# A change to a kernel

A Trainium2 kernel in raw Bass. Each change is traced through the code before it is run; then its result is given, and at the end why.

## The inputs

From the reference program:

~~~python
kernel_name = 'mk_metaformer_d1_conv_nchw128_r2_27ddea'
_drawn_inputs = setup_inputs
def setup_inputs(seed: int=0):
    np.random.seed(seed)
    _w = jnp.asarray
    def _rec_inputs():
        import jax
        import jax.numpy as jnp
        _gk = jax.random.key(seed)
        x = -7.109e-05 + 0.9999 * jax.random.normal(jax.random.fold_in(_gk, 1), (8, 64, 128, 128), jnp.float32)
        return x
    x = _rec_inputs()
    def _L0_conv_setup():
        import jax, jax.numpy as jnp
        import numpy as np
        C = 64
        GROUPS = 8
        EPS = 1e-05
        key = jax.random.key(seed)
        ks = jax.random.split(key, 7)
        x = jax.random.normal(ks[0], (8, C, 128, 128), dtype=jnp.float32)
        gn_w = jax.random.normal(ks[1], (C,), dtype=jnp.float32) * 0.02 + 1.0
        gn_b = jax.random.normal(ks[2], (C,), dtype=jnp.float32) * 0.02
        w1 = jax.random.normal(ks[3], (C, C), dtype=jnp.float32) * (1.0 / np.sqrt(C))
        b1 = jax.random.normal(ks[4], (C,), dtype=jnp.float32) * 0.02
        w2 = jax.random.normal(ks[5], (C, C), dtype=jnp.float32) * (1.0 / np.sqrt(C))
        b2 = jax.random.normal(ks[6], (C,), dtype=jnp.float32) * 0.02
        return {'x': x, 'gn_w': gn_w, 'gn_b': gn_b, 'w1': w1, 'b1': b1, 'w2': w2, 'b2': b2}
    _L0_conv_all = _L0_conv_setup()
    _L0_conv_in = {k: v for k, v in _L0_conv_all.items() if k in ('gn_w', 'gn_b', 'w1', 'b1', 'w2', 'b2')}
    del _L0_conv_all
    def _L0_ffn_setup():
        import jax, jax.numpy as jnp
        import numpy as np
        B, S, D, E, H, O, K = (256, 1024, 64, 32, 256, 64, 8)
        key = jax.random.key(seed)
        k0, k1, k2, k3 = jax.random.split(key, 4)
        x = jax.random.normal(k0, (B, S, D), dtype=jnp.float32)
        gate_w = jax.random.normal(k1, (E, D), dtype=jnp.float32) * (1.0 / np.sqrt(D))
        gate_b = jnp.zeros((E,), dtype=jnp.float32)
        weight1 = jax.random.uniform(k2, (E, D + 1, H), dtype=jnp.float32, minval=-1.0, maxval=1.0) * (1.0 / np.sqrt(D + 1))
        weight2 = jax.random.uniform(k3, (E, H + 1, O), dtype=jnp.float32, minval=-1.0, maxval=1.0) * (1.0 / np.sqrt(H + 1))
        return {'x': x, 'gate_w': gate_w, 'gate_b': gate_b, 'weight1': weight1, 'weight2': weight2}
    _L0_ffn_all = _L0_ffn_setup()
    _L0_ffn_in = {k: v for k, v in _L0_ffn_all.items() if k in ('gate_w', 'gate_b', 'weight1', 'weight2')}
    del _L0_ffn_all
    return {'x': x, 'L0_conv_gn_w': _L0_conv_in['gn_w'], 'L0_conv_gn_b': _L0_conv_in['gn_b'], 'L0_conv_w1': _L0_conv_in['w1'], 'L0_conv_b1': _L0_conv_in['b1'], 'L0_conv_w2': _L0_conv_in['w2'], 'L0_conv_b2': _L0_conv_in['b2'], 'L0_ffn_gate_w': _L0_ffn_in['gate_w'], 'L0_ffn_gate_b': _L0_ffn_in['gate_b'], 'L0_ffn_weight1': _L0_ffn_in['weight1'], 'L0_ffn_weight2': _L0_ffn_in['weight2']}
def setup_inputs(seed=0):
    import zlib
    import numpy as np
    out = dict(_drawn_inputs(seed))
    spreads = {'L0_ffn_gate_b': (0.0, 0.8)}
    factors = {'L0_conv_gn_w': 7.238,
     'L0_conv_gn_b': 8.0,
     'L0_conv_b1': 21.524,
     'L0_conv_b2': 5.331,
     'L0_ffn_gate_w': 8.0,
     'L0_ffn_weight1': 8.0,
     'L0_ffn_weight2': 8.0}
    for name, (base, spread) in spreads.items():
        noise = np.random.default_rng([zlib.crc32(name.encode()), seed]).standard_normal(out[name].shape)
        drawn = base * np.exp(spread * noise) if base else spread * noise
        out[name] = jnp.asarray(drawn.astype(out[name].dtype))
    for name, factor in factors.items():
        out[name] = (out[name] * factor).astype(out[name].dtype)
    return out
~~~

## The kernel

This version passes the check below. Parts that the changes do not touch are left out, as marked.

~~~python
from contextlib import ExitStack
import concourse.bass as bass
from concourse import mybir
F32 = mybir.dt.float32
F32R = mybir.dt.float32r
U32 = mybir.dt.uint32
ALU = mybir.AluOpType
ACT = mybir.ActivationFunctionType
AX = mybir.AxisListType
P = 128
C = 64
HALVES = 2
NB = 8
PIX = 128 * 128
HW = PIX // HALVES
CH = 512
SUB = 256
NCH = HW // CH
GRP = 4
NG = NCH // GRP
NE = 32
K = 8
HID = 256
EPS_C = 1e-6
# ... lines 25 to 30 stand in the diff
MRG = 2 * CAND + PIECES
STEPS = NCH + 1
L_AT = {1: (0, 1), 2: (2, 3), 3: (4, 5), 8: (6, 7)}
C_AT = {s: tuple(range(GRP * (s - 4), GRP * (s - 3))) for s in range(4, 8)}
S_AT = {9: (0, 1), 10: (2, 3, 4, 5), 11: (6, 7, 8, 9), 12: (10, 11, 12, 13), 13: (14, 15)}
# ... lines 36 to 41 stand in the diff
    def of(t):
        return ([("L", k) for k in L_AT.get(t, ())] if tl else []) + \
               ([("C", k) for k in C_AT.get(t, ())] + [("S", k) for k in S_AT.get(t, ())] if p1 else [])
    return of(s), sum(len(of(t)) for t in range(s))
def spread_base(it):
    if isinstance(it, int):
        return (it + 1) * NSPREAD if it < 1 else 2 * NSPREAD + (NL + NSPREAD) * min(it - 1, 6) + NL * max(it - 7, 0)
    return 2 * NSPREAD + (NL + NSPREAD) * (it - 1)
def chunk_of(s):
    return GRP * (s % GRP) + s // GRP
# ... lines 52 to 58 stand in the diff
            return ctx.enter_context(nc.sbuf_tensor(name, shape, dt))
        def bank(name):
            return ctx.enter_context(nc.psum_tensor(name, [P, CH], F32))
        def sem(name):
            return ctx.enter_context(nc.semaphore(name))
        xs = [sb(f"xs{i}", [P, HW]) for i in range(2)]
        us = [sb(f"us{i}", [P, HW]) for i in range(2)]
        lg = [sb(f"lg{i}", [P, HW // 2]) for i in range(2)]
        hid = [sb(f"hid{i}", [P, CH]) for i in range(2)]
        tok = [sb(f"tok{i}", [P, HALVES, GRP, C]) for i in range(2)]
        sqc = sb("sqc", [P, GRP, CH])
        sqx = sb("sqx", [P, GRP, CH])
        junk = sb("junk", [P, 2, CH], mybir.dt.bfloat16)
        ident = sb("ident", [P, P])
# ... lines 73 to 75 left out
        gsel = sb("gsel", [P, P])
# ... lines 77 to 80 left out
        gbd = sb("gbd", [P, C])
        gcen = sb("gcen", [P, C])
        vecs = sb("vecs", [P, 4])
        gate_bias = sb("gate_bias", [NE, 1])
        ones = junk[:, 0, 0:2 * P].bitcast(F32)
        kmask = sb("kmask", [P, 4])
        esel = sb("esel", [P, NE])
# ... lines 88 to 94 left out
        lnv, y0, ta, tb = (sb(n, [P, SUB]) for n in ("lnv", "y0", "ta", "tb"))
# ... lines 96 to 120 left out
        pvt = sb("pvt", [P, 2 * GATHERS])
        offs = sb("offs", [P, 1])
        idxf = sb("idxf", [P, GATHERS])
# ... lines 124 to 136 stand in the diff
        lgp = pe_b[:, 0:SUB]
        mrg_p = st1[0:NE, 0:4 * MRG]
# ... lines 139 to 144 stand in the diff
        bc_filled, bc_used = sem("bc_filled"), sem("bc_used")
        sqc_done, sumsq_done = sem("sqc_done"), sem("sumsq_done")
        lnv_done, y0_ready, rstd_steps, rstd_ready = (sem(n) for n in ("lnv_done", "y0_ready", "rstd_steps", "rstd_ready"))
        usq_done, s_done = sem("usq_done"), sem("s_done")
        gn_steps, gnred_ready, gnps_done, gnv_ready = (sem(n) for n in ("gn_steps", "gnred_ready", "gnps_done", "gnv_ready"))
        gnln_done, gny_ready, gnbias_ready, w1n_ready = (sem(n) for n in ("gnln_done", "gny_ready", "gnbias_ready", "w1n_ready"))
        c_done, h_done, d_done, x1_done = (sem(n) for n in ("c_done", "h_done", "d_done", "x1_done"))
        e_done, lcopy_done, t_done, tok_done = (sem(n) for n in ("e_done", "lcopy_done", "t_done", "tok_done"))
        sqx_done, grp_done = sem("sqx_done"), sem("grp_done")
        stored = [sem(f"stored{i}") for i in range(2)]
        msq_done, var2_ready, ln2_done, y2_ready = (sem(n) for n in ("msq_done", "var2_ready", "ln2_done", "y2_ready"))
        tail_steps, rstd2_ready = sem("tail_steps"), sem("rstd2_ready")
# ... lines 157 to 173 stand in the diff
            j = chunk_of(s)
            return buf[:, CH * j:CH * (j + 1)]
        def piece(buf, i):
# ... lines 177 to 179 left out
        def wait(eng, s, value):
            if not isinstance(value, int) or value > 0:
                eng.wait_ge(s, value)
        def hold(eng, cell):
            eng.tensor_tensor(cell, second[:, 0:1], second[:, 0:1], ALU.mult)
        class Steps:
            def __init__(self, eng, s, base):
                self.eng, self.sem, self.base, self.n = eng, s, base, 0
# ... lines 188 to 196 left out
        def _(sp):
            def load(b, m, slot):
                for h in range(HALVES):
                    dst = xs[slot][C * h:C * h + C, :].rearrange("c (k q n) -> c k q n", k=GRP, q=NG)[:, :, m, :]
# ... lines 201 to 205 left out
            for vec, src in enumerate((gn_w, gn_b, b1, b2)):
                for h in range(HALVES):
                    sp.dma_start(vecs[C * h:C * h + C, vec:vec + 1], src.rearrange("(c a) -> c a", a=1)).then_inc(w_in, 16)
            sp.dma_start(gate_bias[:], gate_b.rearrange("(e a) -> e a", a=1)).then_inc(w_in, 16)
            sp.wait_ge(const_d, 1)
            for h in range(HALVES):
                r = slice(C * h, C * h + C)
                sp.dma_start(w1bd[r, r], w1T).then_inc(w_in, 16)
                sp.dma_start(w2bd[r, r], w2T).then_inc(w_in, 16)
                sp.dma_start(gbd[r, NE * h:NE * h + NE], gateT).then_inc(w_in, 16)
            for m in range(NG):
                load(1, m, 1)
            def iteration(it, par, loads):
# ... lines 219 to 226 stand in the diff
                        sp.wait_ge(grp_done, it * NG + m + 1)
                        load(it + 2, m, par)
            iteration(0, 0, True)
            with sp.Fori(0, 2) as i:
                iteration(2 * i + 1, 1, True)
                iteration(2 * i + 2, 0, True)
# ... lines 233 to 244 stand in the diff
            def sub_sum(dst, src, s, sub, start):
                c, q = s % GRP, 2 * (s // GRP) + sub
                col = CH * chunk_of(s) if src.shape[-1] == HW else CH * (s % GRP)
                return pe.matmul(dst[32 * c:32 * c + 32], stat_w[:, q, :], src[:, col + SUB * sub:col + SUB * sub + SUB],
                                 start=start, stop=True, skip_group_check=True)
            def sum_group(dst, src, m, first):
                for sub in range(2):
                    for c in range(GRP):
                        mm = sub_sum(dst, src, GRP * m + c, sub, first and m == 0 and sub == 0)
                return mm
            def spread_chunk(dst, stat, j):
                c = j // GRP
                for sub in range(2):
                    w = 2 * C * (2 * (j % GRP) + sub)
                    mm = pe.matmul(dst[:, SUB * sub:SUB * sub + SUB], spread[32 * c:32 * c + 32, w:w + 2 * C],
                                   stat[32 * c:32 * c + 32, :], start=True, stop=True)
                return mm
            def iteration(it, par, p1, p2, tl):
                b, n, t = it, it + 1, it - 1
                nxt = 1 - par
                def spread_stat(job, i, s):
                    kind, k = job
                    count = spread_base(it) + i
# ... lines 268 to 292 left out
                def logits_and_tokens(s):
                    pe.wait_ge(x1_done, NCH * b + s + 1)
                    wait(pe, lcopy_done, NCH * b + s)
                    col = CH * chunk_of(s)
                    for slot in range(2):
                        mm = pe.matmul(lgp[C * slot:C * slot + C], gcen[:],
                                       xs[par][:, col + SUB * slot:col + SUB * slot + SUB], start=True, stop=True)
                    mm.then_inc(e_done, 1)
                    wait(pe, tok_done, NCH * b + s)
                    for k in range(4):
                        mm = pe.transpose(pt[:, P * k:P * k + P], xs[par][:, col + k:col + CH:4], ident[:])
                    mm.then_inc(t_done, 1)
                for s in range(STEPS):
                    jobs, before = spreads(s, p1, tl)
# ... lines 307 to 311 left out
                    if tl and s == STEPS - 1:
                        pe.wait_ge(pv_ready, t + 1)
# ... lines 314 to 319 stand in the diff
                        spread_stat(*job)
                    if p2 and s >= 1:
                        logits_and_tokens(s - 1)
                    if p1 and s - 1 in C_AT:
                        m = s - 1 - min(C_AT)
                        pe.wait_ge(sqc_done, NCH * n + GRP * (m + 1))
                        sum_group(st1[:, SUB:2 * SUB], sqc[:].rearrange("p g n -> p (g n)"), m, True).then_inc(sumsq_done, 1)
# ... lines 327 to 330 left out
                    if p2 and (s > GRP and s % GRP == 1 or s == NCH):
                        m = NG - 1 if s == NCH else s // GRP - 1
                        pe.wait_ge(sqx_done, NCH * b + GRP * (m + 1))
                        sum_group(st2[:, SUB:2 * SUB], sqx[:].rearrange("p g n -> p (g n)"), m, False).then_inc(grp_done, 1)
                    if p1 and s in SUMX_AT:
# ... lines 336 to 339 left out
                        for m in SUMX_AT[s]:
                            pe.wait_ge(x_in[m], 32 * (n + 1))
                            mm = sum_group(st1[:, 0:SUB], xs[nxt][:], m, True)
                        if m == NG - 1:
                            mm.then_inc(sumx_done, 1)
                    if tl and s == MERGE_AT:
# ... lines 346 to 349 left out
                        for r in range(4):
                            mm = pe.matmul(mrg_p[:, MRG * r:MRG * r + MRG], ident[:, NE * r:NE * r + NE], cnd[:],
                                           start=True, stop=True)
                        mm.then_inc(mrg_done, 1)
                    if p1 and s == GN_AT + 1:
                        pe.wait_ge(gnred_ready, 2 * (n + 1))
                        pe.matmul(gn_p, gsel[:], gs[:], start=True, stop=True).then_inc(gnps_done, 1)
# ... lines 357 to 362 stand in the diff
            pe.wait_ge(const_v, CONST_V + 1)
            iteration(-1, 1, True, False, False)
            iteration(0, 0, True, True, False)
            with pe.Fori(0, 3) as i:
                iteration(2 * i + 1, 1, True, True, True)
# ... lines 368 to 409 stand in the diff
        def _(act):
            def rsqrt_start(v, ln, y, eps, ln_done, y_ready, count):
                nc.scalar.activation(ln, v, ACT.Ln, bias=eps).then_inc(ln_done, 1)
                act.wait_ge(ln_done, count)
                nc.scalar.activation(y, ln, ACT.Exp, scale=-0.5).then_inc(y_ready, 1)
            def token_rsqrt(part, b0, b1):
                act.wait_ge(rvar_ready, part + 1)
                n = slice(GATHERS * b0, GATHERS * b1)
                rsqrt_start(tr[:, 1, n], tr[:, 3, n], tr[:, 2, n], 0.0, rln_done, ry_ready, part + 1)
            def iteration(it, par, p1, p2, tl):
                b, n, t = it, it + 1, it - 1
                nxt = 1 - par
                def relu(b, par, s):
                    act.wait_ge(c_done, NCH * b + s + 1)
                    wait(act, d_done, NCH * b + s - 1)
# ... lines 425 to 438 left out
                for s in range(STEPS):
# ... lines 440 to 448 left out
                    if p2 and s >= 1:
# ... lines 450 to 454 left out
                        nc.scalar.activation(tok[(s - 1) % 2][:].rearrange("p h t c -> p t h c"),
                                             pt[:].rearrange("p (t h c) -> p t h c", t=4, h=2), ACT.Copy).then_inc(tok_done, 1)
                    squares(s, False)
                    if tl and s == 0:
                        act.wait_ge(grp_done, NG * (t + 1))
                        nc.scalar.activation(ta[:], st2[:, 0:SUB], ACT.Square).then_inc(msq_done, 1)
                        act.wait_ge(var2_ready, t + 1)
                        rsqrt_start(v2[:], ta[:], y2[:], 0.0, ln2_done, y2_ready, t + 1)
                    if p1 and s == RSTD_AT:
                        act.wait_ge(sumsq_done, NG * (n + 1))
                        act.wait_ge(const_v, CONST_V)
                        nc.scalar.activation(lnv[:], st1[:, SUB:2 * SUB], ACT.Ln, bias=gt[:, 10:11]).then_inc(lnv_done, 1)
                        act.wait_ge(lnv_done, n + 1)
                        nc.scalar.activation(y0[:], lnv[:], ACT.Exp, scale=-0.5).then_inc(y0_ready, 1)
                    if tl and s in EXP_AT:
                        i = EXP_AT[s]
# ... lines 471 to 478 stand in the diff
                        nc.scalar.activation(dexp[:], cval[:, 0:4 * CAND:K], ACT.Exp, bias=gbm[:, 1:2]).then_inc(tval_done, 1)
                    if p1 and s == GN_AT + 1:
# ... lines 481 to 485 left out
            with act.Fori(0, 3) as i:
                iteration(2 * i + 1, 1, True, True, True)
# ... lines 488 to 496 stand in the diff
                b, n, t = it, it + 1, it - 1
                nxt = 1 - par
                tail = Steps(dve, tail_steps, TAIL_STEPS * t if tl else 0)
                def pix(i):
                    return cnd[:, CAND + K * i:CAND + K * (i + 1)]
                def use_spread(job, i):
                    kind, k = job
                    dve.wait_ge(bc_filled, spread_base(it) + i + 1)
                    stat = bc[i % 2][:]
                    if kind == "L":
# ... lines 507 to 509 left out
                        ins = nc.vector.tensor_tensor(lt, lt, stat, ALU.mult)
                    elif kind == "C":
                        ins = nc.vector.tensor_tensor(chunk(us[nxt], k), chunk(xs[nxt], k), stat, ALU.subtract)
                    else:
                        ins = nc.vector.tensor_tensor_reduce(chunk(us[nxt], k), chunk(us[nxt], k), stat, 1.0, 0.0,
                                                             ALU.mult, ALU.add, gsum[:, k:k + 1])
                    ins.then_inc(bc_used, 1)
                for s in range(STEPS):
                    jobs, before = spreads(s, p1, tl)
# ... lines 519 to 548 left out
                    if tl and s == 0:
# ... lines 550 to 553 left out
                        nc.vector.scalar_tensor_tensor(out=rstd2_s[:], in0=hi[:].bitcast(F32), scalar=second[:], in1=tb[:],
                                                       op0=ALU.mult, op1=ALU.add).then_inc(rstd2_ready, 1)
                    if tl and s in MAX_AT:
                        i = MAX_AT[s]
                        dve.wait_ge(bc_used, spread_end(it, "L", 2 * i + 1, p1, tl))
                        hold(dve, spare[:, 0:1])
                        tail(nc.vector.max(cnd[:, K * i:K * i + K], piece(lg[nxt], i)))
                    if tl and s in FIND_AT:
                        i = FIND_AT[s]
                        hold(dve, spare[:, 0:1])
                        tail(nc.vector.max_index(top_i[:], cnd[:, K * i:K * i + K], piece(lg[nxt], i)))
                        tail(nc.vector.tensor_scalar(nmax[:, i:i + 1], cnd[:, K * i:K * i + 1], -1.0, None, ALU.mult))
                        tail(nc.vector.tensor_scalar(top_hi[:], top_i[:], 0xFFFFFF00, None, ALU.bitwise_and))
# ... lines 567 to 574 stand in the diff
                        tail(nc.vector.tensor_copy(cpix[:].rearrange("e (r k) -> e r k", r=4), m4[:, :, CAND:2 * CAND]))
                        tail(nc.vector.tensor_copy(csum[:].rearrange("e (r k) -> e r k", r=4), m4[:, :, 2 * CAND:]))
                        tail(nc.vector.tensor_copy(cval[:].rearrange("e (r k) -> e r k", r=4), m4[:, :, 0:CAND]))
# ... lines 578 to 584 left out
                    def pixels(half):
                        ks = slice(K // 2 * half, K // 2 * (half + 1))
                        onehot = onehots[p1]
                        shape = [NE, K // 2, 4 * CAND]
                        tail(nc.vector.tensor_tensor(onehot, iota[:].unsqueeze(1).broadcast_to(shape),
# ... lines 590 to 595 stand in the diff
                    if p1 and s == GN_AT + 1:
                        link = Steps(dve, gn_steps, GN_STEPS * n)
                        dve.wait_ge(usq_done, NCH * (n + 1))
                        nc.vector.tensor_reduce(gs[:, 1:2], gsq[:], AX.X, ALU.add).then_inc(gnred_ready, 1)
# ... lines 600 to 626 left out
                    if tl and s == GN_AT + 2:
                        nc.vector.tensor_scalar(pv[:, K:2 * K], tval[:], gbm[:, 3:4], None, ALU.mult).then_inc(pv_ready, 1)
                    if tl and s == STEPS - 1:
                        dve.wait_ge(rep_done, t + 1)
# ... lines 631 to 637 stand in the diff
                        tail(nc.vector.tensor_copy(tv_all[:, at, :], pvt[:, GATHERS:].unsqueeze(1)))
                        nc.vector.tensor_scalar(offs[:], offs[:], float(PIX), None, ALU.add).then_inc(idx_ready, 1)
                        assert tail.n == TAIL_STEPS, tail.n
            lns = Steps(dve, ln_steps, 0)
            def token_norm(part, b0, b1):
                dve.wait_ge(rows_in[part], 16 * GATHERS * (b1 - b0))
                n0, n1 = GATHERS * b0, GATHERS * b1
# ... lines 645 to 651 stand in the diff
                lns(nc.vector.tensor_tensor(zz, r, mean.unsqueeze(2).broadcast_to(shape), ALU.subtract))
                lns(nc.vector.tensor_tensor(q, zz, zz, ALU.mult))
                lns(nc.vector.tensor_reduce(var, q, AX.X, ALU.add))
                nc.vector.tensor_scalar(var, var, 1.0 / C, EPS, ALU.mult, ALU.add).then_inc(rvar_ready, 1)
                dve.wait_ge(ry_ready, part + 1)
                newton(lns, var, y, a, 0.0)
# ... lines 658 to 663 stand in the diff
            cv(nc.vector.memset(gbd[:], 0.0))
            nc.vector.memset(gt[:, 0:10], 0.0).then_inc(const_d, 1)
            for r in range(4):
# ... lines 667 to 671 left out
            for h in range(HALVES):
                for d in range(2):
                    ins = nc.vector.memset(sw[C * h:C * h + C, h + 16 * d:h + 16 * d + 34 * 7 + 1:34], 1.0 / C)
# ... lines 675 to 682 left out
            for h in range(HALVES):
                ins = nc.vector.memset(cen[C * h:C * h + C, C * h:C * h + C], 1.0 / C)
            cv(ins)
            nc.vector.tensor_tensor(cen[:], ident[:], cen[:], ALU.subtract).then_inc(const_v, 1)
            dve.wait_ge(w_in, 16 * 15)
            dve.wait_ge(const_t, 1)
            nc.vector.tensor_copy(gcen[:], pe_b[:, 0:C]).then_inc(const_v, 1)
            dve.wait_ge(const_v, CONST_V + 1)
            iteration(-1, 1, True, False, False)
            iteration(0, 0, True, True, False)
            with dve.Fori(0, 3) as i:
                iteration(2 * i + 1, 1, True, True, True)
# ... lines 695 to 734 stand in the diff
            nc.gpsimd.memset(ident[:], 0.0)
            nc.gpsimd.memset(gsel[:], 1.0 / (GN_GROUP * PIX))
            nc.gpsimd.memset(lg[0][:, 0:1024], 0.0)
# ... lines 738 to 750 left out
            for h in range(HALVES):
# ... lines 752 to 754 left out
                                           channel_multiplier=1))
                pat = [[0, 2], [GN_GROUP, C // GN_GROUP], [0, GN_GROUP]]
# ... lines 757 to 766 stand in the diff
                        xc = chunk(xs[par], s)
                        nc.gpsimd.tensor_tensor(sqx[:, s % GRP, :], xc, xc, ALU.mult).then_inc(sqx_done, 1)
                    if p1:
                        for k in ADD_AT.get(s, ()):
                            pool.wait_ge(bc_used, spread_end(it, "S", k, p1, tl))
                            nc.gpsimd.tensor_tensor(chunk(xs[nxt], k), chunk(xs[nxt], k), chunk(us[nxt], k),
                                                    ALU.add).then_inc(s_done, 1)
            iteration(-1, 1, True, False, False)
            iteration(0, 0, True, True, False)
            with pool.Fori(0, 3) as i:
                iteration(2 * i + 1, 1, True, True, True)
# ... lines 778 to 801 stand in the diff
    import concourse.bacc as bacc
    from concourse.bass_utils import run_bass_kernel_spmd
    ins = {
# ... lines 805 to 812 left out
    arrays, args = {}, []
    for name, a in ins.items():
# ... lines 815 to 822 stand in the diff
~~~

## The check

Each version is built for the chip and then run in the instruction-level simulator with its race detector on. The run must end, and the outputs must be finite and agree with the reference within bounds. A version can fail by a data race, a semaphore race, a deadlock, NaN or inf, wrong values, a read of memory that it has not written, or a refusal by the build. The simulator fills memory that was never written with NaN and refuses most reads of bytes that still belong to an earlier tile.

## Change 1, to the kernel above

~~~diff
--- before.py
+++ after.py
@@ -25,6 +25,8 @@
 EPS = 1e-5
 GN_GROUP = 8
 GATHERS = K * NE // P
+SHARED = 5
+ORDER = (0, 5, 1, 6, 2, 7, 3, 4)
 PIECES = 4
 PIECE = HW // 2 // PIECES
 CAND = PIECES * K
@@ -36,6 +38,8 @@
 ADD_AT = {10: (0, 1), 11: (2, 3), 12: (4, 5), 13: (6, 7), 14: (8, 9), 15: (10, 11, 12), 16: (13, 14, 15)}
 MAX_AT, FIND_AT, EXP_AT = {1: 0, 2: 1, 3: 2, 9: 3}, {1: 0, 2: 1, 4: 2, 9: 3}, {2: 0, 3: 1, 8: 2, 10: 3}
 SUMX_AT = {0: (0, 1), 1: (2,), 2: (3,)}
+NORM_AT = 13
+PAIR_AT = (14, 15, 16)
 MEAN_AT, RSTD_AT, GN_AT, MERGE_AT = 3, 8, 13, 11
 NL, NSPREAD = 2 * PIECES, 2 * NCH
 def spreads(s, p1, tl):
@@ -52,7 +56,7 @@
 def spread_end(it, kind, k, p1, tl):
     every = [job for s in range(STEPS) for job in spreads(s, p1, tl)[0]]
     return spread_base(it) + every.index((kind, k)) + 1
-def mk_metaformer_kernel(nc, x, gn_w, gn_b, w1T, b1, w2T, b2, gateT, gate_b, e_w1, e_w2, out):
+def mk_metaformer_kernel(nc, x, gn_w, gn_b, w1T, b1, w2T, b2, gateT, gate_b, e_w1, e_w2, *outs):
     ctx = ExitStack()
     with ctx:
         def sb(name, shape, dt=F32):
@@ -124,13 +128,26 @@
         idx_all = sb("idx_all", [P, NB, GATHERS], U32)
         px_all = sb("px_all", [P, NB, GATHERS])
         tv_all = sb("tv_all", [P, NB, GATHERS])
-        rows_all = sqx[:].rearrange("p g n -> p (g n)")[:, 0:NB * GATHERS * C].rearrange(
-            "p (b g c) -> p b g c", b=NB, g=GATHERS)
-        zs = sqc[:].rearrange("p g n -> p (g n)")[:, 2 * CH:4 * CH].rearrange(
-            "p (b g c) -> p b g c", b=NB, g=GATHERS)
         tr = sb("tr", [P, 6, NB * GATHERS])
-        z = sb("z", [P, GATHERS, C])
-        pooled = lg[0][0:C + 1, 0:NE * NB].rearrange("c (e b) -> c e b", b=NB)
+        def batches(ap):
+            return ap.rearrange("p (b g c) -> p b g c", b=NB, g=GATHERS)
+        sqc_f = sqc[:].rearrange("p g n -> p (g n)")
+        rows_all = batches(sqc_f[:, 0:NB * GATHERS * C])
+        zs = batches(sqc_f[:, 2 * CH:2 * CH + NB * GATHERS * C])
+        ones = gsel
+        ew1 = us[0][0:C + 1, :].rearrange("d (e n) -> d e n", e=NE)
+        ew2 = xs[0][:, 0:NE * 2 * C].rearrange("p (e k o) -> p e k o", e=NE, k=2)
+        eb2 = gbd[0:NE, :]
+        eq = xs[0][:, HW // 2:HW].rearrange("p (b f i) -> p b f i", b=NB, f=GATHERS)
+        pool_f = lg[0][0:C + 1, 0:NE * NB + 3 * NB]
+        zsq = lg[0][:, 1024:2048]
+        diag = lg[0][:, 2048:2048 + CH]
+        hg = us[1][:, 0:4 * CH]
+        ht = us[1][:, 4 * CH:5 * CH]
+        eot = us[1][:, 5 * CH:7 * CH]
+        zc = us[1][:, 7 * CH:9 * CH].rearrange("p (b g c) -> p b g c", b=NB, g=GATHERS)
+        id2 = gcen
+        eb2t = tb[:, 0:NE]
         bc = [bank(f"bc{i}") for i in range(2)]
         pc, pd, pe_b, pt = bank("pc"), bank("pd"), bank("pe_b"), bank("pt")
         st1, st2 = bank("st1"), bank("st2")
@@ -139,6 +156,7 @@
         rep_p = st1[:, 300:300 + 2 * K]
         gn_p = st1[:, 340:342]
         gnb_p = st1[:, 344:345]
+        h_banks, t_banks, add_banks = (pd, pe_b, pt, st2), (bc[0], pc, st1, bc[1]), (pt, st2)
         w_in, x_in = sem("w_in"), [sem(f"x_in{m}") for m in range(NG)]
         const_p, const_v, const_d, const_t = sem("const_p"), sem("const_v"), sem("const_d"), sem("const_t")
         sumx_done, mean_ready, mean_steps = sem("sumx_done"), sem("mean_ready"), sem("mean_steps")
@@ -157,17 +175,22 @@
         top_ready, expl_done, mrg_done, bias_ready = (sem(n) for n in ("top_ready", "expl_done", "mrg_done", "bias_ready"))
         tval_done, pv_ready, rep_done, idx_ready = (sem(n) for n in ("tval_done", "pv_ready", "rep_done", "idx_ready"))
         rows_in = [sem("rows_in0"), sem("rows_in1")]
+        scattered = [sem(f"scattered{i}") for i in range(len(outs))]
+        late_ready, zero_ready, ht_ready = sem("late_ready"), sem("zero_ready"), sem("ht_ready")
+        t2_done = sem("t2_done")
         ln_steps, rvar_ready, rln_done, ry_ready = (sem(n) for n in ("ln_steps", "rvar_ready", "rln_done", "ry_ready"))
         z_ready, pool_done, pooled_ready = (sem(n) for n in ("z_ready", "pool_done", "pooled_ready"))
         ew_in, l1_done, gelu_done, l2_done = (sem(n) for n in ("ew_in", "l1_done", "gelu_done", "l2_done"))
         eo_ready, ob_done, diag_ready = (sem(n) for n in ("eo_ready", "ob_done", "diag_ready"))
-        pxr_done, eq_ready, add_done, row_ready, scattered = (
-            sem(n) for n in ("pxr_done", "eq_ready", "add_done", "row_ready", "scattered"))
+        pxr_done, eq_ready, z_done, add_done, row_ready = (
+            sem(n) for n in ("pxr_done", "eq_ready", "z_done", "add_done", "row_ready"))
         pex_done, ebias_ready = sem("pex_done"), sem("ebias_ready")
         pool_steps, const_steps = sem("pool_steps"), sem("const_steps")
         x_h = x.rearrange("b c (h m q n) -> b h c m q n", h=HALVES, m=GRP, q=NG)
-        out_t = out.rearrange("b (h j p t) c -> b j p h (t c)", h=HALVES, j=NCH, p=P)
-        out_rows = out.rearrange("b p c -> (b p) c")
+        out_ts = [o.rearrange("b (h j p t) c -> b j p h (t c)", h=HALVES, j=NCH, p=P) for o in outs]
+        out_rows = [o.rearrange("b p c -> (b p) c") for o in outs]
+        def tensor_of(b):
+            return max(b - SHARED + 1, 0)
         MEAN_STEPS, RSTD_STEPS, GN_STEPS, TAIL_STEPS = 1, 4, 7, 46
         CONST_P, CONST_V = 1, 1
         def chunk(buf, s):
@@ -219,8 +242,11 @@
                 for s in range(NCH + 1):
                     if s < NCH:
                         sp.wait_ge(tok_done, it * NCH + s + 1)
-                        dst = out_t[it, chunk_of(s)] if isinstance(it, int) else \
-                            out_t[bass.ds(it, 1), chunk_of(s)].rearrange("a p h n -> (a p) h n")
+                        if isinstance(it, int):
+                            q = tensor_of(it)
+                            dst = out_ts[q][it if q == 0 else 0, chunk_of(s)]
+                        else:
+                            dst = out_ts[0][bass.ds(it, 1), chunk_of(s)].rearrange("a p h n -> (a p) h n")
                         sp.dma_start(dst, tok[s % 2][:].rearrange("p h t c -> p h (t c)")).then_inc(stored[s % 2], 16)
                     if loads and (s > GRP and s % GRP == 1 or s == NCH):
                         m = NG - 1 if s == NCH else s // GRP - 1
@@ -233,12 +259,10 @@
             iteration(5, 1, True)
             iteration(6, 0, False)
             sp.wait_ge(grp_done, 7 * NG)
-            sp.dma_start(us[0][0:C + 1, :].rearrange("d (e n) -> d e n", e=NE),
-                         e_w1.rearrange("e d n -> d e n")).then_inc(ew_in, 16)
+            sp.dma_start(ew1, e_w1.rearrange("e d n -> d e n")).then_inc(ew_in, 16)
             for k in range(2):
-                sp.dma_start(xs[0][:, 0:NE * 2 * C].rearrange("p (e k o) -> p e k o", e=NE, k=2)[:, :, k, :],
-                             e_w2[:, k * P:(k + 1) * P, :].rearrange("e p o -> p e o")).then_inc(ew_in, 16)
-            sp.dma_start(xs[0][0:NE, NE * 2 * C:NE * 2 * C + C], e_w2[:, HID, :]).then_inc(ew_in, 16)
+                sp.dma_start(ew2[:, :, k, :], e_w2[:, k * P:(k + 1) * P, :].rearrange("e p o -> p e o")).then_inc(ew_in, 16)
+            sp.dma_start(eb2, e_w2[:, HID, :]).then_inc(ew_in, 16)
             iteration(7, 1, False)
         @block.tensor
         def _(pe):
@@ -314,6 +338,17 @@
                         pe.matmul(rep_p, rep[:], pv[:], start=True, stop=True).then_inc(rep_done, 1)
                     for job in jobs[:first(jobs)]:
                         spread_stat(*job)
+                    if p2 and not p1 and s in PAIR_AT:
+                        spread_pixels(s - 14)
+                    if not p1 and not p2 and s == 4:
+                        pe.wait_ge(ew_in, 64)
+                        pe.wait_ge(tok_done, NCH * NB)
+                        for par in range(2):
+                            mm = pe.matmul(pt[C * par:C * par + C, 0:NE], eb2, ident[0:NE, 0:NE], start=True, stop=True)
+                        mm.then_inc(pex_done, 1)
+                        pe.wait_ge(z_ready, 1)
+                        pe.wait_ge(h_done, NCH * NB)
+                        pool_rows(0, 6)
                     if p2 and s < NCH:
                         conv2(s)
                     for job in jobs[first(jobs):]:
@@ -357,6 +392,16 @@
                     if p1 and s == GN_AT + 2:
                         pe.wait_ge(gnbias_ready, n + 1)
                         pe.matmul(gnb_p, w1bd[:], gt[:, 7:8], start=True, stop=True).then_inc(gnps_done, 1)
+            def pool_rows(b0, b1):
+                for b in range(b0, b1):
+                    for g in range(GATHERS):
+                        mm = pe.matmul(pc[0:C, NE * b:NE * b + NE], zs[:, b, g, :], esel[:],
+                                       start=(g == 0), stop=(g == GATHERS - 1))
+                mm.then_inc(pool_done, 1)
+            def spread_pixels(p):
+                pe.wait_ge(diag_ready, p + 1)
+                wait(pe, eq_ready, p - 1)
+                pe.matmul(bc[p % 2][:], ones[:], diag, start=True, stop=True).then_inc(pxr_done, 1)
             pe.wait_ge(const_v, CONST_V)
             pe.wait_ge(w_in, 16 * 15)
             pe.matmul(pe_b[:, 0:C], cen[:], gbd[:], start=True, stop=True).then_inc(const_t, 1)
@@ -368,42 +413,43 @@
                 iteration(2 * i + 2, 0, True, True, True)
             iteration(7, 1, False, True, True)
             iteration(8, 0, False, False, True)
-            ew1 = us[0][0:C + 1, :].rearrange("d (e n) -> d e n", e=NE)
-            ew2 = xs[0][:, 0:NE * 2 * C].rearrange("p (e k o) -> p e k o", e=NE, k=2)
-            eb2 = xs[0][0:NE, NE * 2 * C:NE * 2 * C + C]
-            pe.wait_ge(ew_in, 64)
-            pe.transpose(pt[0:C, 0:NE], eb2, ident[0:NE, 0:NE]).then_inc(pex_done, 1)
+            spread_pixels(3)
             pe.wait_ge(z_ready, 2)
-            for b in range(NB):
-                for g in range(GATHERS):
-                    mm = pe.matmul(bc[0][0:C, NE * b:NE * b + NE], zs[:, b, g, :], esel[:],
-                                   start=(g == 0), stop=(g == GATHERS - 1))
-            mm.then_inc(pool_done, 1)
+            pool_rows(6, NB)
             pe.wait_ge(pooled_ready, 1)
             for e in range(NE):
+                grp, slot = e // 4, e % 4
+                mm = pe.matmul(h_banks[grp // 2][32 * slot:32 * slot + 32, HID * (grp % 2):HID * (grp % 2) + HID],
+                               pool_f[:, NB * e:NB * e + 32], ew1[:, e, :], start=True, stop=True, skip_group_check=True)
+                if e % 8 == 7:
+                    mm.then_inc(l1_done, 1)
+            for i in range(4):
+                pe.wait_ge(gelu_done, i + 1)
+                if i == 3:
+                    pe.wait_ge(eq_ready, 4)
+                for k in range(4):
+                    mm = pe.transpose(t_banks[i][:, P * k:P * k + P], hg[:, CH * i + P * k:CH * i + P * k + P], ident[:])
+                mm.then_inc(t2_done, 1)
+            for e in range(0, NE, 2):
+                if e % 8 == 0:
+                    pe.wait_ge(ht_ready, e // 8 + 1)
                 for k in range(2):
-                    mm = pe.matmul(pc[:, 16 * e + 8 * k:16 * e + 8 * k + 8], ew1[:, e, P * k:P * k + P], pooled[:, e, :],
-                                   start=True, stop=True)
-            mm.then_inc(l1_done, 1)
-            pe.wait_ge(gelu_done, 1)
-            for e in range(NE):
-                for k in range(2):
-                    mm = pe.matmul(pd[0:C, 8 * e:8 * e + 8], ew2[:, e, k, :], hid[0][:, 16 * e + 8 * k:16 * e + 8 * k + 8],
-                                   start=(k == 0), stop=(k == 1))
+                    for par in range(2):
+                        col = 32 * (2 * (e // 4) + k) + NB * ((e + par) % 4)
+                        mm = pe.matmul(pd[C * par:C * par + C, NB * (e // 2):NB * (e // 2) + NB], ew2[:, e + par, k, :],
+                                       ht[:, col:col + NB], start=(k == 0), stop=(k == 1), skip_group_check=True)
             mm.then_inc(l2_done, 1)
             pe.wait_ge(eo_ready, 1)
-            for b in range(NB):
-                wait(pe, row_ready, b)
-                pe.matmul(pt[:, 0:C], us[1][0:C, P * b:P * b + P], ident[0:C, 0:C],
-                          start=True, stop=True).then_inc(ob_done, 1)
-                pe.wait_ge(diag_ready, b + 1)
+            for i, b in enumerate(ORDER):
+                pe.matmul(pe_b[:, C * b:C * b + C], eot[:, P * b:P * b + P], id2[:], start=True, stop=True)\
+                    .then_inc(ob_done, 1)
+            pe.wait_ge(eq_ready, 4)
+            for i, b in enumerate(ORDER):
+                pe.wait_ge(z_done, i + 1)
                 for g in range(GATHERS):
-                    mm = pe.matmul(bc[0][:, P * g:P * g + P], ones, hid[0][:, P * g:P * g + P], start=True, stop=True)
-                mm.then_inc(pxr_done, 1)
-                pe.wait_ge(eq_ready, b + 1)
-                for g in range(GATHERS):
+                    col = GATHERS * C * (i // 2) + C * g
                     for f in range(GATHERS):
-                        mm = pe.matmul(bc[1][:, C * g:C * g + C], sqc[:, f, P * g:P * g + P], z[:, f, :],
+                        mm = pe.matmul(add_banks[i % 2][:, col:col + C], eq[:, b, f, P * g:P * g + P], zc[:, b, f, :],
                                        start=(f == 0), stop=(f == GATHERS - 1))
                 mm.then_inc(add_done, 1)
         @block.scalar
@@ -471,8 +517,8 @@
                         act.wait_ge(top_ready, PIECES * t + i + 1)
                         nc.scalar.activation(piece(lg[nxt], i), piece(lg[nxt], i), ACT.Exp, bias=nmax[:, i:i + 1],
                                              accum_out=cnd[:, 2 * CAND + i:2 * CAND + i + 1]).then_inc(expl_done, 1)
-                    if tl and not p2 and s == MERGE_AT:
-                        token_rsqrt(0, 0, NB - 1)
+                    if p2 and not p1 and s == NORM_AT:
+                        token_rsqrt(0, 0, 6)
                     if tl and s == MERGE_AT + 2:
                         act.wait_ge(bias_ready, t + 1)
                         nc.scalar.activation(tval[:], fval[:], ACT.Exp, bias=gbm[:, 1:2]).then_inc(tval_done, 1)
@@ -488,9 +534,11 @@
                 iteration(2 * i + 2, 0, True, True, True)
             iteration(7, 1, False, True, True)
             iteration(8, 0, False, False, True)
-            token_rsqrt(1, NB - 1, NB)
-            act.wait_ge(l1_done, 1)
-            nc.scalar.activation(hid[0][:], pc[:], ACT.Gelu).then_inc(gelu_done, 1)
+            token_rsqrt(1, 6, NB)
+            nc.scalar.preload_act_table_set("gelu_and_others")
+            for i in range(4):
+                act.wait_ge(l1_done, i + 1)
+                nc.scalar.activation(hg[:, CH * i:CH * i + CH], h_banks[i][:], ACT.Gelu).then_inc(gelu_done, 1)
         @block.vector
         def _(dve):
             def iteration(it, par, p1, p2, tl):
@@ -567,8 +615,10 @@
                         tail(nc.vector.scalar_tensor_tensor(out=pix(i), in0=top_i[:], scalar=rowoff[:], in1=top_hi[:],
                                                             op0=ALU.add, op1=ALU.add))
                         nc.vector.tensor_scalar(pix(i), pix(i), float(2 * PIECE * i), None, ALU.add).then_inc(top_ready, 1)
-                    if tl and not p2 and s == MERGE_AT:
-                        token_norm(0, 0, NB - 1)
+                    if p2 and not p1 and s == 0:
+                        nc.vector.tensor_copy(idx_all[:, SHARED:SHARED + 1, :], px_all[:, SHARED:SHARED + 1, :]).then_inc(late_ready, 1)
+                    if p2 and not p1 and s == 2:
+                        nc.vector.memset(ones[:], 1.0)
                     if tl and s == MERGE_AT + 1:
                         dve.wait_ge(mrg_done, t + 1)
                         m4 = mrg_p.rearrange("e (r k) -> e r k", r=4)
@@ -590,6 +640,20 @@
                                                      fposf[:, ks].unsqueeze(2).broadcast_to(shape), ALU.is_equal))
                         tail(nc.vector.tensor_tensor(onehot, onehot, cpix[:].unsqueeze(1).broadcast_to(shape), ALU.mult))
                         tail(nc.vector.tensor_reduce(pv[:, ks], onehot, AX.X, ALU.add))
+                    if p2 and not p1 and s == NORM_AT:
+                        token_norm(0, 0, 6)
+                    if p2 and not p1 and s in PAIR_AT:
+                        equal_pixels(s - 14)
+                    if p2 and not p1 and s + 1 in PAIR_AT:
+                        diagonals(s - 13)
+                    if not p1 and not p2 and s == 0:
+                        lns(nc.vector.memset(pool_f, 1.0))
+                        lns(nc.vector.memset(eot, 0.0))
+                        lns(nc.vector.tensor_tensor(id2[:], ident[:, 0:C], ident[:, C:P], ALU.add))
+                    if not p1 and not p2 and s == 8:
+                        dve.wait_ge(pex_done, 1)
+                        nc.vector.tensor_copy(eb2t, pt[:, 0:NE]).then_inc(ebias_ready, 1)
+                        dve.wait_ge(ebias_ready, 1)
                     if p1 and s == GN_AT:
                         dve.wait_ge(bc_used, spread_end(it, "S", NCH - 1, p1, tl))
                         nc.vector.tensor_reduce(gs[:, 0:1], gsum[:], AX.X, ALU.add).then_inc(gnred_ready, 1)
@@ -631,7 +695,8 @@
                         tail(nc.vector.tensor_tensor(pvm[:], kmask[:].unsqueeze(1).broadcast_to([P, 2 * GATHERS, 4]),
                                                      rep_p.rearrange("p (a k) -> p a k", k=4), ALU.mult))
                         tail(nc.vector.tensor_reduce(pvt[:], pvm[:], AX.X, ALU.add))
-                        tail(nc.vector.tensor_scalar(idxf[:], pvt[:, 0:GATHERS], offs[:], None, ALU.add))
+                        tail(nc.vector.tensor_scalar(idxf[:], pvt[:, 0:GATHERS], 0.0 if isinstance(it, int) else offs[:],
+                                                     None, ALU.add))
                         at = slice(t, t + 1) if isinstance(t, int) else bass.ds(t, 1)
                         tail(nc.vector.tensor_copy(idx_all[:, at, :], idxf[:].unsqueeze(1)))
                         tail(nc.vector.tensor_copy(px_all[:, at, :], pvt[:, 0:GATHERS].unsqueeze(1)))
@@ -645,7 +710,7 @@
                 shape = [P, n1 - n0, C]
                 r = rows_all.rearrange("p b g c -> p (b g) c")[:, n0:n1]
                 zz = zs.rearrange("p b g c -> p (b g) c")[:, n0:n1]
-                q = us[1][:, n0 * C:n1 * C].rearrange("p (n c) -> p n c", c=C)
+                q = zsq[:, n0 * C:n1 * C].rearrange("p (n c) -> p n c", c=C)
                 mean, var, y, a, rs, ws = (tr[:, i, n0:n1] for i in range(6))
                 lns(nc.vector.tensor_reduce(mean, r, AX.X, ALU.add))
                 lns(nc.vector.tensor_scalar(mean, mean, 1.0 / C, None, ALU.mult))
@@ -658,6 +723,19 @@
                 lns(nc.vector.scalar_tensor_tensor(out=rs, in0=a, scalar=1.5, in1=y, op0=ALU.add, op1=ALU.mult))
                 lns(nc.vector.tensor_tensor(ws, rs, tv_all[:, b0:b1].rearrange("p b g -> p (b g)"), ALU.mult))
                 nc.vector.tensor_tensor(zz, zz, ws.unsqueeze(2).broadcast_to(shape), ALU.mult).then_inc(z_ready, 1)
+            def diagonals(p):
+                pairs = px_all[:, 2 * p:2 * p + 2, :].rearrange("p b g -> p (b g)")
+                shape = [P, 2 * GATHERS, P]
+                nc.vector.tensor_tensor(diag.rearrange("p (n i) -> p n i", i=P), ident[:].unsqueeze(1).broadcast_to(shape),
+                                        pairs.unsqueeze(2).broadcast_to(shape), ALU.mult).then_inc(diag_ready, 1)
+            def equal_pixels(p):
+                dve.wait_ge(pxr_done, p + 1)
+                for i, b in enumerate((2 * p, 2 * p + 1)):
+                    for f in range(GATHERS):
+                        ins = nc.vector.tensor_scalar(eq[:, b, f, :], bc[p % 2][:, SUB * i:SUB * i + SUB],
+                                                      px_all[:, b, f:f + 1], None, ALU.is_equal)
+                ins.then_inc(eq_ready, 1)
+                dve.wait_ge(eq_ready, p + 1)
             cv = Steps(dve, const_steps, 0)
             nc.vector.memset(w1bd[:], 0.0)
             nc.vector.memset(w2bd[:], 0.0)
@@ -695,40 +773,38 @@
                 iteration(2 * i + 2, 0, True, True, True)
             iteration(7, 1, False, True, True)
             iteration(8, 0, False, False, True)
-            token_norm(1, NB - 1, NB)
-            lns(nc.vector.memset(pooled, 1.0))
-            dve.wait_ge(pool_done, 1)
-            nc.vector.tensor_copy(pooled[0:C, :, :].rearrange("c e b -> c b e"),
-                                  bc[0][0:C, 0:NE * NB].rearrange("c (b e) -> c b e", b=NB)).then_inc(pooled_ready, 1)
-            dve.wait_ge(pex_done, 1)
-            nc.vector.tensor_copy(tb[0:C, 0:NE], pt[0:C, 0:NE]).then_inc(ebias_ready, 1)
-            dve.wait_ge(ebias_ready, 1)
+            diagonals(3)
+            token_norm(1, 6, NB)
+            dve.wait_ge(pool_done, 2)
+            nc.vector.tensor_copy(pool_f[0:C, 0:NE * NB].rearrange("c (e b) -> c b e", b=NB),
+                                  pc[0:C, 0:NE * NB].rearrange("c (b e) -> c b e", b=NB)).then_inc(pooled_ready, 1)
+            equal_pixels(3)
+            for i in range(4):
+                dve.wait_ge(t2_done, i + 1)
+                nc.vector.tensor_copy(ht[:, P * i:P * i + P].rearrange("p (a b) -> p a b", b=NB),
+                                      t_banks[i][:].rearrange("p (a r) -> p a r", r=32)[:, :, 0:NB]).then_inc(ht_ready, 1)
             dve.wait_ge(l2_done, 1)
-            for kk in range(4):
+            for par in range(2):
+                rows, shape = slice(C * par, C * par + C), [C, 4, NE // 2, NB]
                 ins = nc.vector.tensor_tensor(
-                    us[1][0:C, 0:NB * P].rearrange("o (b k e) -> o k e b", b=NB, k=4)[:, kk],
-                    tb[0:C, 0:NE].unsqueeze(2).broadcast_to([C, NE, NB]),
-                    pd[0:C, 0:NE * NB].rearrange("o (e b) -> o e b", b=NB), ALU.add)
+                    eot[rows].rearrange("o (b k e) -> o k e b", b=NB, k=4)[:, :, par:NE:2, :],
+                    eb2t[rows, par:NE:2].unsqueeze(1).unsqueeze(3).broadcast_to(shape),
+                    pd[rows, 0:NE // 2 * NB].rearrange("o (e b) -> o e b", b=NB).unsqueeze(1).broadcast_to(shape), ALU.add)
             ins.then_inc(eo_ready, 1)
-            dve.wait_ge(eo_ready, 1)
-            dve.wait_ge(usq_done, NCH * NB)
-            ins = nc.vector.memset(ones, 1.0)
-            for b in range(NB):
-                dve.wait_ge(ob_done, b + 1)
-                if b >= 1:
-                    dve.wait_ge(add_done, b)
-                for g in range(GATHERS):
-                    nc.vector.tensor_scalar(hid[0][:, P * g:P * g + P], ident[:], px_all[:, b, g:g + 1], None, ALU.mult)
-                    ins = nc.vector.tensor_scalar(z[:, g, :], pt[:, 0:C], tv_all[:, b, g:g + 1], None, ALU.mult)
-                ins.then_inc(diag_ready, 1)
-                dve.wait_ge(pxr_done, b + 1)
-                for g in range(GATHERS):
-                    ins = nc.vector.tensor_scalar(sqc[:, g, 0:GATHERS * P], bc[0][:, 0:GATHERS * P], px_all[:, b, g:g + 1],
-                                                  None, ALU.is_equal)
-                ins.then_inc(eq_ready, 1)
-                dve.wait_ge(add_done, b + 1)
+            def contributions(i):
+                b = ORDER[i]
+                dve.wait_ge(ob_done, i + 1)
+                shape = [P, GATHERS, C]
+                nc.vector.tensor_tensor(zc[:, b], pe_b[:, C * b:C * b + C].unsqueeze(1).broadcast_to(shape),
+                                        tv_all[:, b].unsqueeze(2).broadcast_to(shape), ALU.mult).then_inc(z_done, 1)
+            dve.wait_ge(ob_done, NB)
+            for i in range(NB):
+                contributions(i)
+            for i, b in enumerate(ORDER):
+                dve.wait_ge(add_done, i + 1)
                 rv = rows_all[:, b].rearrange("p g c -> p (g c)")
-                nc.vector.tensor_tensor(rv, rv, bc[1][:, 0:GATHERS * C], ALU.add).then_inc(row_ready, 1)
+                col = GATHERS * C * (i // 2)
+                nc.vector.tensor_tensor(rv, rv, add_banks[i % 2][:, col:col + GATHERS * C], ALU.add).then_inc(row_ready, 1)
         @block.gpsimd
         def _(pool):
             cp = Steps(pool, pool_steps, 0)
@@ -757,10 +833,22 @@
                 cp(nc.gpsimd.affine_select(out=v, in_=v, compare_op=ALU.is_ge, fill=0.0, base=GN_GROUP - 1, pattern=pat,
                                            channel_multiplier=-1))
             nc.gpsimd.memset(lg[1][:, 0:1], 0.0).then_inc(const_p, 1)
+            def gather(b):
+                last = max(b, SHARED - 1)
+                for q in range(2):
+                    pool.wait_ge(stored[q], 16 * (NCH // 2) * (last + 1))
+                pool.wait_ge(idx_ready, last + 1)
+                pool.wait_ge(late_ready, 1)
+                for g in range(GATHERS):
+                    nc.gpsimd.indirect_dma_start(
+                        rows_all[:, b, g, :], None, out_rows[tensor_of(b)],
+                        bass.IndirectOffsetOnAxis(ap=idx_all[:, b, g:g + 1], axis=0)).then_inc(rows_in[b >= 6], 16)
             def iteration(it, par, p1, p2, tl):
                 b, n, t = it, it + 1, it - 1
                 nxt = 1 - par
                 for s in range(STEPS):
+                    if p2 and not p1 and 1 <= s <= 6:
+                        gather(s - 1)
                     if p2 and s < NCH:
                         pool.wait_ge(x1_done, NCH * b + s + 1)
                         wait(pool, grp_done, NG * b + s // GRP)
@@ -778,24 +866,20 @@
                 iteration(2 * i + 2, 0, True, True, True)
             iteration(7, 1, False, True, True)
             iteration(8, 0, False, False, True)
-            for q in range(2):
-                pool.wait_ge(stored[q], 16 * (NCH // 2) * NB)
-            pool.wait_ge(grp_done, NG * NB)
-            for b in range(NB):
-                if b in (0, NB - 1):
-                    pool.wait_ge(idx_ready, NB - 1 if b == 0 else NB)
+            gather(6)
+            gather(7)
+            before = [0] * len(outs)
+            for i, b in enumerate(ORDER):
+                pool.wait_ge(row_ready, i + 1)
+                q = tensor_of(b)
                 for g in range(GATHERS):
+                    wait(pool, scattered[q], 16 * before[q])
                     nc.gpsimd.indirect_dma_start(
-                        rows_all[:, b, g, :], None, out_rows,
-                        bass.IndirectOffsetOnAxis(ap=idx_all[:, b, g:g + 1], axis=0)).then_inc(rows_in[b == NB - 1], 16)
-            for b in range(NB):
-                pool.wait_ge(row_ready, b + 1)
-                for g in range(GATHERS):
-                    wait(pool, scattered, 16 * (GATHERS * b + g))
-                    nc.gpsimd.indirect_dma_start(
-                        out_rows, bass.IndirectOffsetOnAxis(ap=idx_all[:, b, g:g + 1], axis=0),
-                        rows_all[:, b, g, :], None).then_inc(scattered, 16)
-            pool.wait_ge(scattered, 16 * GATHERS * NB)
+                        out_rows[q], bass.IndirectOffsetOnAxis(ap=idx_all[:, b, g:g + 1], axis=0),
+                        rows_all[:, b, g, :], None).then_inc(scattered[q], 16)
+                    before[q] += 1
+            for q in range(len(outs)):
+                pool.wait_ge(scattered[q], 16 * before[q])
 def kernel(x, L0_conv_gn_w, L0_conv_gn_b, L0_conv_w1, L0_conv_b1, L0_conv_w2, L0_conv_b2,
            L0_ffn_gate_w, L0_ffn_gate_b, L0_ffn_weight1, L0_ffn_weight2):
     import numpy as np
@@ -815,8 +899,11 @@
         a = np.ascontiguousarray(a)
         arrays[f"in_{name}"] = a
         args.append(nc.dram_tensor(f"in_{name}", a.shape, mybir.dt.from_np(a.dtype), kind="ExternalInput").ap())
-    args.append(nc.dram_tensor("out_rows", (NB, PIX, C), F32, kind="ExternalOutput").ap())
+    names = []
+    for i, count in enumerate([SHARED] + [1] * (NB - SHARED)):
+        names.append(f"out_rows{i}")
+        args.append(nc.dram_tensor(names[-1], (count, PIX, C), F32, kind="ExternalOutput").ap())
     mk_metaformer_kernel(nc, *args)
     r = run_bass_kernel_spmd(nc, [arrays], core_ids=[0])
-    got = r.results[0]["out_rows"]
+    got = np.concatenate([r.results[0][name] for name in names])
     return np.ascontiguousarray(got.transpose(0, 2, 1)).reshape(NB, C, 128, 128)
~~~

### Trace

1. Hunks in order.
   - Constants: `SHARED=5`, `ORDER`, `NORM_AT=13`, `PAIR_AT`.
   - Output becomes four tensors.
   - Aliases: `rows_all` and `zs` in `sqc`; `ones=gsel`; `eb2` in `gbd`; `eq` in `xs[0]` 4096:8192; `pool_f`, `zsq` and `diag` in `lg[0]`; `hg`, `ht`, `eot` and `zc` in `us[1]`; `id2=gcen`; `eb2t` in `tb`.
   - Bank lists `h_banks`, `t_banks`, `add_banks`.
   - Semaphores `scattered[q]`, `late_ready`, `ht_ready`, `t2_done`, `z_done`.
   - SP stores pick a tensor, and the `eb2` load has a new destination.
   - PE gains `spread_pixels`, early `pool_rows` and a new expert MLP.
   - ACT moves `token_rsqrt` and runs four Gelus.
   - DVE gains `diagonals`, `equal_pixels`, `contributions` and an early norm.
   - Pool gathers inside iteration 7 and scatters in `ORDER`.

2. Output split. `tensor_of(b)` gives 0 for b=0..4, then 1, 2, 3. SP's Fori covers it=1..4, all on `out_ts[0]`; it=5,6,7 use index 0 of their own one-batch tensors. The host concatenates 5+1+1+1=8 batches. Shapes agree.

3. Are the gather indices local? Batches 0..4 need `offs`=b*PIX, computed in iterations 1..5. Batch 5 is computed in iteration 6, inside the Fori, so its index carries 5*PIX, which is out of bounds for a one-batch tensor. The line `tensor_copy(idx_all[:, SHARED:SHARED + 1, :], px_all[...])` replaces it with the bare pixel, and every gather waits `late_ready`. Batches 6 and 7 come from integer iterations and add 0.0.

4. Gather waits. `gather(0..4)` need `stored[q]`>=16*8*5=640 and `idx_ready`>=5. `gather(5)` at s=6 needs 768 and 6, both produced by iterations 5 and 6. `gather(6)` and `gather(7)` follow iteration 8, with 896/7 and 1024/8. `rows_in[0]` reaches 16*2*6=192 and `rows_in[1]` reaches 64, matching `16 * GATHERS * (b1 - b0)`. No DMA still storing writes a tensor being gathered: during iteration 7 the stores go to tensor 3.

5. Do gathers overwrite live `sqc`? Its last squares are for n=7 in iteration 6. PE's sums feed ACT through `sumsq_done`, then DVE's normalisation, then the DVE copy with `late_ready`. The definition of `onehots` is left out, so its aliasing cannot be checked.

6. Iteration 7 pipeline.
   - DVE s=13 does norm part 0, then `diagonals(0)`; s=14 `equal_pixels(0)`, `diagonals(1)`; s=15 1, 2; s=16 `equal_pixels(2)`.
   - PE s=14 spreads pair 0 after `diag_ready`>=1, s=15 pair 1, s=16 pair 2 after `eq_ready`>=1.
   - Nothing in DVE s=13 needs PE's `conv2(14)`, so no cycle appears.
   - Single `diag` is rewritten only after `pxr_done`. `ones` is set at s=2 on DVE, after GN's read of `gsel` finished in iteration 6.
   - `zsq` at s=13 follows the merge wait `mrg_done` at s=12. The wait from that merge to `expl_done` is left out.
   - ACT waits `rvar_ready` before computing `tval`. The DVE's own wait on `tval_done` is left out.

7. Bank `bc[0]` holds pair 2, and iteration 8's first spread writes the same bank. That spread carries `rstd2_s`, written by DVE at iteration 8 s=0, after `equal_pixels(2)`. PE's wait on it stands in left-out lines. `spread_pixels(3)` uses `bc[1]` after `diag_ready`>=4, after all iteration 8 uses on DVE.

8. Iteration 8 setup. `memset(eot)` and the write of `id2` over `gcen` follow the tail block at s=0. That block depends on ACT's `msq_done`, which follows `grp_done`>=32, behind PE's last logits. PE s=4 waits `ew_in`>=64 (four DMAs of 16) and `tok_done`>=128 before writing `pt`, and `h_done`>=128 before `pc`. DVE copies `pt` after `pex_done`, and `ebias_ready` closes the read of `eb2t`.

9. Layer 1. `pool_f[:, NB * e:NB * e + 32]` at e=31 reads 248:280, and the width is 256+24=280, set to 1.0. Expert e fills quadrant e%4 of bank e//8, columns 256*((e//4)%2). Each bank is complete at `l1_done`. Rows 8..31 of a quadrant are finite extras.

10. Transpose columns. Block k of bank i lands in `ht` at 128i+32k+8*slot. The reader uses 32*(2*(e//4)+k)+8*(e%4). For e=13, k=1: 32*7+8=232; the writer has i=1, block 3, slot 1: 128+96+8=232. Equal. `bc[1]` is reused at i=3 only after `eq_ready`>=4.

11. Layer 2. The two parities write partitions 0..63 and 64..127 of `pd`, so their clears hit different quadrants. The Trainium skill's page "PSUM — Partial Sum Buffer" states that a `first_mm` clear covers the bank on the quadrants written, so interleaving `par` inside `k` keeps both sums. The bias add writes even experts on the lower half and odd experts on the upper half of `eot`. Multiplying by `id2` adds the halves, and the other entries are the zeros from the memset.

12. Is `pe_b` read while written? `dve.wait_ge(ob_done, NB)` precedes all `contributions`, so PE has left that bank. `zc` is consumed after `z_done`>=i+1.

13. `add_banks`: order index i=0..7 alternates `pt`, `st2` at columns 0,0,128,128,...,384,384, so no bytes overlap. DVE reads index 0 from `pt` after `add_done`>=1, but PE has no wait on `row_ready` before indices 2, 4 and 6 in `pt`. Are they ordered? DVE issues all eight contributions first, so PE has at least `z_done`>=7 and may have finished index 6. Nothing forces that. The same PSUM page says a TensorE write and a VectorE read in one bank and quadrant at once collide, whatever the columns. This stays open and depends on timing. Alternating banks keeps adjacent indices apart once DVE is caught up with PE, but not during catch-up.

14. Scatter. `row_ready` counts follow `ORDER`. Each tensor's scatters are serial through `wait(pool, scattered[q], 16 * before[q])`: tensor 0 ends at 160, the others at 32. All gathers from a tensor precede via `rows_in`, and the final waits cover all four. Weights go to `us[0]`, `xs[0]` and `gbd` after `grp_done`>=28, when batch 6 is finished.

15. Weighing. Indices, counts, layouts and byte-level ordering agree throughout. The riskiest access is DVE reading `add_banks[i % 2]` while PE may be filling later columns of that bank. On bytes it is closed by `dve.wait_ge(add_done, i + 1)`; on banks only timing separates them. A narrow forecast of a pass follows, with the bank conflict as the main alternative.

Verdict before the run: it passes the check (chance of passing: 57 in 100).

### Result

The version failed with a data race.

~~~text
PsumBankConflict: PSUM bank conflict (core 0): DVE READ(pt) and the earlier PE WRITE(pt) both use PSUM bank 5, partitions 0-31, and nothing orders them: the earlier instruction is PE instruction #2899 and engine DVE is only synchronized with PE instructions through #2891.
Prior Instruction I-3088 :  PE Matmult out=[dt.float32@pt_set+192:[[512, 128], [1, 64]]] in=[dt.float32@us1_set+3776:[[8192, 128], [1, 64]], dt.float32@xs0_set+4992:[[8192, 128], [1, 128]]] start_tensor_calc=False stop_tensor_calc=True tile_size=(128, 128) tile_position=(0, 0)  update:S[add_done]++1
Current Instruction I-6317 : DVE TensorTensor wait:S[add_done]>=1 out=[dt.float32@sqc_set:[[2048, 128], [1, 128]]] in=[dt.float32@sqc_set:[[2048, 128], [1, 128]], dt.float32@pt_set:[[512, 128], [1, 128]]] op=AluOpType.add  update:S[row_ready]++1
~~~

## Trying a fix

Step 13 found this fault. DVE's `add_done`>=1 read of `pt` is index 0; PE #2899, writing `pt` from column 192, closes index 2 (batch 1), eight instructions past #2891. PE must wait for `row_ready`>=i-1 before index i, covering `pt` and `st2` alike.

~~~diff
--- before.py
+++ after.py
@@ -447,4 +447,5 @@
             for i, b in enumerate(ORDER):
                 pe.wait_ge(z_done, i + 1)
+                wait(pe, row_ready, i - 1)
                 for g in range(GATHERS):
                     col = GATHERS * C * (i // 2) + C * g
~~~

Index i now starts only after DVE has read index i-2 from the same bank, so every `pt` and `st2` write follows that read. Indices 0 and 1 need no wait. No cycle arises: all `contributions` precede the adds, and the add of i-2 needs only `add_done`>=i-1, which PE posts before this wait. The increments of `row_ready` come from DVE in order. The remaining risk is a fault in the scatters or the values that the stop hid. Chance of passing: 88 in 100.

The patched version passed the check.

The patched version passed, which confirms the missing wait and shows no second fault behind it in this check; it was not run on a chip. The patch cures the fault. It gives up only PE's run-ahead by two or more indices: index i+1 may still be written while DVE adds index i, because they lie in different banks. The split output, early gathers and new expert layers stay.

## Why change 1 failed

The rule that decides the case is in the message and on the PSUM page of the Trainium skill: the conflict is per bank and 32-partition quadrant, so separate columns and the byte order from `add_done` are not enough. Before change 1, `wait(pe, row_ready, b)` stood ahead of each batch's matmuls, so DVE had finished its add from `bc[1]` before PE wrote that bank again.

By that page an overlapping TensorE write and VectorE read raises `PSUM_COLLISION` and mostly corrupts the read, so on a chip the kernel could end in error with wrong rows when they overlap. This was not run on a chip.

The trace in hindsight. Step 13 found the missing wait, "PE has no wait on `row_ready` before indices 2, 4 and 6 in `pt`", with the bank rule cited. It then left the matter open as one that "depends on timing", and step 15 forecast a pass although "on banks only timing separates them". The assumption was that an unordered pair might escape. The race detector faults a pair because "nothing orders them", so the missing wait decided it.

The printed code was enough. Once the contributions are issued, DVE's only wait before the first add is `add_done`>=1, and `z_done`>=3, posted before any add, already lets PE write index 2. The diff removes the old loop's `wait(pe, row_ready, b)`, and step 1 did not list that. Step 13 also says that alternation does not keep adjacent indices apart "during catch-up". Adjacent indices always lie in different banks; the pairs at risk are those an even distance apart, in `st2` as well as in `pt`.

To carry over. When a per-item PSUM handoff becomes a ring of two banks, check that the TensorE write of item i is ordered after the VectorE read of item i-2, even where the columns differ. Two accesses from different engines to one bank and quadrant that nothing orders are a fault, whatever the timing looks like.
